# A change to a kernel

A Trainium2 kernel in raw Bass. Each change is traced through the code before it is run; then its result is given, and at the end why.

## The inputs

From the reference program:

~~~python
kernel_name = 'mk_xattn_ffn_d1_seqx_r8_f024b9'
~~~

The reference program's inputs, by name, type and shape:

~~~text
x: float32 [8, 256, 256]
ctx_512: float32 [8, 64, 64]
L0_xattn_Wq: float32 [256, 256]
L0_xattn_Wkv_expand: float32 [512, 64]
L0_xattn_Wout: float32 [256, 256]
L0_ffn_w1: float32 [1024, 256]
L0_ffn_g1: float32 [256]
L0_ffn_w2: float32 [1024, 256]
L0_ffn_g2: float32 [256]
L0_ffn_w3: float32 [256, 1024]
L0_ffn_g3: float32 [1024]
~~~

## The kernel

This version passes the check below. Parts that the changes do not touch are left out, as marked.

~~~python
import concourse.bass as bass
from concourse import mybir
from contextlib import ExitStack
fp32 = mybir.dt.float32
bf16 = mybir.dt.bfloat16
i16 = mybir.dt.int16
ALU = mybir.AluOpType
ACT = mybir.ActivationFunctionType
AX = mybir.AxisListType
P = 128
ROUND = 1.5 * 2.0 ** 23
INT_BIAS = 0x4080
MASKED = -1.0e36
CLIP = 1e-4
def need(engine, semaphore, value):
    if isinstance(value, int) and value <= 0:
        return
    engine.wait_ge(semaphore, value)
def build_program(nc, x_d, xT_d, ctxT_d, wqT_d, wkvT_d, woutT_d, w1T_d, g1_d, w2T_d, g2_d, w3T_d, g3_d, out_d):
    B, S, D = x_d.shape
    L, _, _, SK = ctxT_d.shape
    H = g3_d.shape[0]
    NH = 16
    HD = D // NH
    TB = S // P
    DC = D // P
    HC = H // P
    HPC = NH // DC
    PR = HPC // 2
    BD = TB * D
    NT = B * TB
    WN = H * D // P
    BLK = WN // P
    stack = ExitStack()
    with stack:
        def sb(name, shape, dt=fp32):
            return stack.enter_context(nc.sbuf_tensor(name, shape, dt))
        def bank(name, columns=512):
            return stack.enter_context(nc.psum_tensor(name, [P, columns], fp32))
        def sem(name):
            return stack.enter_context(nc.semaphore(name))
        x_sb = sb("x_sb", [P, NT * D])
        xT = sb("xT", [P, B, DC, S])
        w_in = sb("w_in", [P, 3 * WN])
        g12 = sb("g12", [P, 2, D])
        g3b = sb("g3b", [P, H])
        ident = sb("ident", [P, P])
# ... lines 48 to 65 left out
        neg_half = sb("neg_half", [P, NT])
# ... lines 67 to 83 left out
        w_ath = sb("w_ath", [P, 3])
        w_down = sb("w_down", [P, 1])
        wT = sb("wT", [P, 3 * WN], bf16)
        wide = bank("wide", 2048)
        bank4, bank5, bank6, bank7 = bank("bank4"), bank("bank5"), bank("bank6"), bank("bank7")
        halves = (bank6, bank7)
        down_banks, hT_banks = (bank4, bank7), (bank5, bank6)
# ... lines 91 to 104 left out
        pT_done, pT_ready, pv_done, rT_done, rT_ready, attnT_ready = map(sem, (
            "pT_done", "pT_ready", "pv_done", "rT_done", "rT_ready", "attnT_ready"))
# ... lines 107 to 109 left out
        ln_in, ln_out, ath_steps, ath_ready = map(sem, ("ln_in", "ln_out", "ath_steps", "ath_ready"))
        tanh_ready, tern_ready = sem("tanh_ready"), sem("tern_ready")
        AHEAD = 6
        def from_(b, first):
            return not isinstance(b, int) or b >= first
        def late(b):
            return isinstance(b, int) and AHEAD <= b < B
# ... lines 117 to 126 left out
        rms_eps = sb("rms_eps", [P, 1])
# ... lines 128 to 133 left out
        dq_x = sb("dq_x", [P, B * TB * 2])
        root_x = sb("root_x", [P, B * TB * 2])
        round_c = sb("round_c", [P, 2])
# ... lines 137 to 141 left out
        sum_sq = sb("sum_sq", [P, 2])
        c_h = sb("c_h", [P, 2, H])
        c_max = sb("c_max", [P, 2])
        r_h = sb("r_h", [P, 2])
        ms_h = sb("ms_h", [P, 2])
        bound_x = sb("bound_x", [P, B * TB * 2])
        bound_h = sb("bound_h", [P, 2])
        m_h = sb("m_h", [P, 2])
        rm_h = sb("rm_h", [P, 2])
        qs_h = sb("qs_h", [P, 2])
        dq_h = sb("dq_h", [P, 2])
        q_h = sb("q_h", [P, 2, H])
        hT = sb("hT", [P, 2, HC, P], bf16)
        y = sb("y", [P, 2, D])
        b_bn, b_stats, xc_ready, u_ready, b_ve, b_a, u_max_ready = map(sem, (
            "b_bn", "b_stats", "xc_ready", "u_ready", "b_ve", "b_a", "u_max_ready"))
        fbb_ready, mx_ready, rmx_ready, qsx_ready, dqx_ready, rootx_ready, boundx_ready = map(sem, (
            "fbb_ready", "mx_ready", "rmx_ready", "qsx_ready", "dqx_ready", "rootx_ready", "boundx_ready"))
        qx_ready, xT_done, xqT_ready = map(sem, ("qx_ready", "xT_done", "xqT_ready"))
        up1_done, up2_done, gate_ready, hh_ready, sq_ready, c_ready, cm_ready = map(sem, (
            "up1_done", "up2_done", "gate_ready", "hh_ready", "sq_ready", "c_ready", "cm_ready"))
        bound_ready, w_down_ready, ms_ready, r_ready, mh_ready, rmh_ready, qsh_ready, dqh_ready = map(sem, (
            "bound_ready", "w_down_ready", "ms_ready", "r_ready", "mh_ready", "rmh_ready", "qsh_ready", "dqh_ready"))
        qh_ready, hT_done, hT_ready, down_done, y_ready = map(sem, (
            "qh_ready", "hT_done", "hT_ready", "down_done", "y_ready"))
        stored = (sem("stored_even"), sem("stored_odd"))
        last_c_ready = sem("last_c_ready")
        def low_half(ap):
            return ap.bitcast(bf16).rearrange("p (n two) -> p n two", two=2)[:, :, 0]
        def schedule(engine, slot):
            for T in range(1, 3 * TB):
                slot(T, T % TB, T // TB)
            with engine.Fori(3, B - 2) as j:
                for t in range(TB):
                    slot(TB * j + t, t, j)
            for T in range(NT - 2 * TB, NT + 3):
                slot(T, T % TB, T // TB)
        def live_tile(T):
            return not isinstance(T, int) or 0 <= T < NT
        def last_tile(T):
            return isinstance(T, int) and T == NT - 1
        def tile_cols(b, t, n=D):
            return bass.ds(b * BD + t * D, n)
        with nc.Block() as block:
            @block.sync
            def _(sp):
                def load_x(b0, n):
                    return sp.dma_start(
                        x_sb[:, b0 * BD:(b0 + n) * BD].rearrange("p (n d) -> p n d", d=D),
                        x_d[b0:b0 + n].rearrange("b (t p) d -> p (b t) d", p=P))
                def load_xT(b0, n):
                    return sp.dma_start(xT[:, b0:b0 + n, :, :], xT_d[:, b0:b0 + n, :, :])
                load_xT(0, 1).then_inc(xT0_in, 16)
                sp.dma_start(ctxT[:], ctxT_d).then_inc(ctx_ld, 16)
                load_x(0, 1).then_inc(x0_in, 16)
                def load_w(i, w):
                    sp.dma_start(w_in[:, i * WN:(i + 1) * WN], w).then_inc(w_ld[i], 16)
                load_x(1, 2).then_inc(x12_in, 16)
                load_xT(1, 2).then_inc(xT12_in, 16)
                load_x(3, B - 3).then_inc(x_in, 16)
                for i, w in enumerate((w1T_d, w2T_d, w3T_d)):
                    load_w(i, w)
                sp.dma_start(woutT[:], woutT_d).then_inc(wout_ld, 16)
                load_xT(3, B - 3).then_inc(xT_in, 16)
                sp.dma_start(g12[:, 0, :], g1_d.partition_broadcast(P)).then_inc(g_ld, 16)
                sp.dma_start(g12[:, 1, :], g2_d.partition_broadcast(P)).then_inc(g_ld, 16)
                sp.dma_start(g3b[:], g3_d.partition_broadcast(P)).then_inc(g_ld, 16)
                def store(T, t):
                    need(sp, y_ready, T + 1)
                    sp.dma_start(out_d.rearrange("b s d -> (b s) d")[bass.ds(T * P, P), :],
                                 y[:, t, :]).then_inc(stored[t], 16)
                with sp.Fori(0, B) as j:
                    for t in range(TB):
                        store(TB * j + t, t)
                for t in range(TB):
                    sp.wait_ge(stored[t], 16 * B)
            @block.gpsimd
            def _(pool):
# ... lines 220 to 230 left out
                g.memset(round_c[:, 0:1], ROUND + INT_BIAS)
                g.memset(round_c[:, 1:2], -float(INT_BIAS))
                g.memset(ones[:], 1.0).then_inc(const_set, 1)
                pool.wait_ge(ones_set, 4)
                g.affine_select(out=ident[:], in_=ident[:], compare_op=ALU.is_equal, fill=0.0, base=0,
                                pattern=[[-1, P]], channel_multiplier=1).then_inc(ident_set, 1)
                g.affine_select(out=mask_h[:], in_=mask_h[:], compare_op=ALU.is_ge, fill=MASKED, base=0,
# ... lines 238 to 293 left out
                def log_branch():
# ... lines 295 to 299 left out
                    step(g.tensor_tensor(out=diff, in0=log, in1=diff, op=ALU.add))
                    g.tensor_scalar(w_ath[:], diff, 0.5 / 127, None, ALU.mult).then_inc(ath_ready, 1)
                    pool.wait_ge(ath_ready, 1)
                    g.tensor_scalar(w_down[:], w_ath[:, 2:3], CLIP / 127, None, ALU.mult).then_inc(w_down_ready, 1)
                def half_sums(b):
                    need(pool, sums_ready, b)
                    for t in range(TB):
                        need(pool, probs_ready, 2 * b + t + 1)
                        e = probs[:, t, :].rearrange("p (n h k) -> p n h k", h=2, k=SK // 2)
                        last = g.tensor_tensor(out=half_sum[:, t, :, :], in0=e[:, :, 0, :], in1=e[:, :, 1, :],
                                               op=ALU.add)
                    last.then_inc(half_ready, 1)
# ... lines 312 to 322 left out
                def token_scale(b):
                    need(pool, rmx_ready, b + 1)
                    need(pool, fbb_ready, b + 1)
                    need(pool, qx_ready, 2 * b)
                    for t in range(TB):
                        last = g.tensor_scalar(qs_x[:, t, :], rm_x[:, t, :], 127.0, fb_bound[:, t:t + 1], ALU.mult, ALU.min)
                    last.then_inc(qsx_ready, 1)
                def scaled(b):
                    need(pool, xc_ready, b + 1)
                    need(pool, qx_ready, 2 * b)
                    for t in range(TB):
                        last = g.tensor_tensor(out=u[:, t, :, :],
                                               in0=xc[:, t, :].unsqueeze(1).to_broadcast([P, 2, D]),
                                               in1=g12[:], op=ALU.mult)
                    last.then_inc(u_ready, 1)
                def iteration(j):
                    if from_(j, 3):
                        token_scale(j - 3)
                    if from_(j, 1):
                        values(j)
                    if from_(j, 2):
                        factor(j - 2)
                    if live(j + 2):
                        keys(j + 2)
                    if from_(j, 2):
                        scaled(j - 2)
                    if live(j + 1):
                        half_sums(j + 1)
                def gained(T, t):
                    need(pool, hh_ready, T + 1)
                    g.tensor_tensor(out=c_h[:, t, :], in0=hh[:, t, :], in1=g3b[:], op=ALU.mult).then_inc(c_ready, 1)
                def scales(T, t, b):
                    now, before = slice(t, t + 1), slice(1 - t, 2 - t)
                    if live_tile(T - 1):
                        need(pool, cm_ready, T)
                        need(pool, bound_ready, T)
                    if live_tile(T):
                        need(pool, sq_ready, T + 1)
                        g.tensor_tensor(out=ms_h[:, now], in0=sum_sq[:, now], in1=rms_eps[:],
                                        op=ALU.add).then_inc(ms_ready, 1)
                    if live_tile(T - 1):
                        g.tensor_scalar(m_h[:, before], c_max[:, before], bound_h[:, before], 127.0, ALU.mult,
                                        ALU.max).then_inc(mh_ready, 1)
                    if live_tile(T):
                        need(pool, ms_ready, T + 1)
                        g.tensor_tensor(out=r_h[:, now], in0=ms_h[:, now], in1=neg_half[:, 0:1],
                                        op=ALU.pow).then_inc(r_ready, 1)
                    if live_tile(T - 1):
                        need(pool, mh_ready, T)
                        need(pool, y_ready, T - 2)
                        g.tensor_tensor(out=dq_h[:, before], in0=m_h[:, before], in1=w_down[:],
                                        op=ALU.mult).then_inc(dqh_ready, 1)
                    if live_tile(T):
                        need(pool, r_ready, T + 1)
                        need(pool, boundx_ready, b + 1)
                        g.tensor_tensor(out=bound_h[:, now], in0=r_h[:, now], in1=bound_x[:, bass.ds(2 * T + 1, 1)],
                                        op=ALU.mult).then_inc(bound_ready, 1)
                def slot(T, t, b):
                    if live_tile(T) and not last_tile(T):
                        gained(T, t)
                    if t == 0 and late(b + AHEAD):
                        factor(b + AHEAD)
                        scaled(b + AHEAD)
                    scales(T, t, b)
                    if t == 1 and late(b + AHEAD):
                        token_scale(b + AHEAD)
                half_sums(0)
# ... lines 390 to 404 left out
                scaled(5)
                token_scale(5)
                slot(0, 0, 0)
                schedule(pool, slot)
            @block.tensor
            def _(pe):
                def transpose(out, in_, n=P):
                    return nc.tensor.matmul(out, in_, ident[0:n, 0:n], is_transpose=True, start=True, stop=True)
# ... lines 413 to 501 left out
                def transposed(bank_, q, n):
                    return nc.tensor.matmul(bank_[:].bitcast(bf16)[:, n * P:(n + 1) * P], low_half(q), ident_h[:],
                                            is_transpose=True, start=True, stop=True)
                def tokens_T(b, bank_):
                    need(pe, xqT_ready, b)
                    for t in range(TB):
                        need(pe, qx_ready, 2 * b + t + 1)
                        for w in range(2):
                            for c in range(DC):
                                last = transposed(bank_, q_x[:, t, w, c * P:(c + 1) * P], (t * 2 + w) * DC + c)
                    last.then_inc(xT_done, 1)
# ... lines 513 to 516 left out
                def iteration(j):
                    if live(j + 1):
                        scores(j + 1)
                    if j == 0:
                        pe.wait_ge(v_set, 2)
                    probs_T(j, 0)
                    if j == 0:
                        values_of(6, bank5)
                    if from_(j, 3):
                        need(pe, rT_ready, j)
                        tokens_T(j - 3, bank5)
                    if from_(j, 1):
                        project(j - 1)
                    probs_T(j, 1)
                    if j == 0:
                        pe.wait_ge(v_set, 4)
                    if j == 1:
                        weight_sum()
                        pe.wait_ge(ws_ready, 1)
                    if from_(j, 3):
                        need(pe, xqT_ready, j - 2)
                    if live(j + 2):
                        query(j + 2)
                    weigh(j)
                    recip_T(j)
# ... lines 542 to 548 left out
                def xqT_cols(T, n):
                    return xqT[:].rearrange("p t n k -> p (t n k)")[:, bass.ds((T * 2 * DC + n) * P, P)]
                def up(T, t, b, w):
                    if w == 0:
                        need(pe, xqT_ready, b + 1)
                        need(pe, gate_ready, T)
                    else:
                        need(pe, hh_ready, T)
                    w_cols = wT[:, w * WN:(w + 1) * WN].rearrange("p (c h) -> p c h", c=DC)
                    for n in range(H // 512):
                        for c in range(DC):
                            last = nc.tensor.matmul(wide[:, (w * 2 + n) * 512:(w * 2 + n + 1) * 512],
                                                    xqT_cols(T, w * DC + c), w_cols[:, c, n * 512:(n + 1) * 512],
                                                    start=(c == 0), stop=(c == DC - 1))
                    last.then_inc((up1_done, up2_done)[w], 1)
                def hidden_T(T, t):
                    need(pe, qh_ready, T + 1)
                    need(pe, hT_ready, T - 1)
                    for n in range(HC):
                        last = transposed(hT_banks[t], q_h[:, t, n * P:(n + 1) * P], n)
                    last.then_inc(hT_done, 1)
                def down(T, t):
                    need(pe, hT_ready, T + 1)
                    if isinstance(T, int) and T in (1, 3):
                        pe.wait_ge(xqT_ready, AHEAD + 1 + T // 2)
                    need(pe, y_ready, T - 1)
                    w_cols = wT[:, 2 * WN:3 * WN].rearrange("p (n d) -> p n d", d=D)
                    for n in range(HC):
                        last = nc.tensor.matmul(down_banks[t][:, 0:D], hT[:, t, n, :], w_cols[:, n, :],
                                                start=(n == 0), stop=(n == HC - 1))
                    last.then_inc(down_done, 1)
                def slot(T, t, b):
                    if live_tile(T + 1):
                        up(T + 1, 1 - t, b + t, 1)
                    if live_tile(T + 2):
                        up(T + 2, t, b + 1, 0)
                    if live_tile(T - 2):
                        down(T - 2, t)
                    if live_tile(T - 1):
                        hidden_T(T - 1, 1 - t)
                    if t == 0 and late(b + AHEAD - 1) and b > 0:
                        need(pe, y_ready, 2 * (b - 1))
                        tokens_T(b + AHEAD - 1, bank7)
                need(pe, shifted, 2 * B)
                up(0, 0, 0, 0)
                up(0, 0, 0, 1)
# ... lines 595 to 601 left out
                slot(0, 0, 0)
                project(7)
                tokens_T(5, bank7)
                need(pe, bank4_free, B)
                schedule(pe, slot)
            @block.scalar
            def _(act):
                a = nc.scalar
# ... lines 610 to 618 left out
                def recip_widen(b):
                    need(act, recip_ready, b + 1)
                    a.copy(recip_w[:].rearrange("p t (n d) -> p (t n) d", d=HD),
                           recip[:].rearrange("p t n -> p (t n)").unsqueeze(2).to_broadcast(
                               [P, TB * NH, HD])).then_inc(recip_wide, 1)
                def recip_T_copy(b):
                    need(act, rT_done, b + 1)
                    a.copy(recipT[:].rearrange("p c s -> p (c s)"), bank5[:]).then_inc(rT_ready, 1)
# ... lines 627 to 655 left out
                def quantise(b):
                    need(act, u_ready, b + 1)
                    need(act, qsx_ready, b + 1)
                    need(act, xT_done, b)
                    for t in range(TB):
                        for w in range(2):
                            last = a.activation(q_x[:, t, w, :], u[:, t, w, :], ACT.Identity,
                                                scale=qs_x[:, t, w:w + 1], bias=round_c[:, 0:1])
                        last.then_inc(qx_ready, 1)
                def tokens_T_copy(b, bank_):
                    need(act, xT_done, b + 1)
                    n = TB * 2 * DC * P
                    a.activation(xqT[:].rearrange("p t n k -> p (t n k)")[:, bass.ds(b * n, n)], bank_[:].bitcast(i16),
                                 ACT.Identity, bias=round_c[:, 1:2]).then_inc(xqT_ready, 1)
                def iteration(j):
                    if from_(j, 2):
                        recip_T_copy(j - 1)
                    if from_(j, 3):
                        quantise(j - 3)
                    recip_widen(j)
                    probs_T_copy(j, 0)
                    if from_(j, 3):
                        tokens_T_copy(j - 3, bank5)
                    if live(j + 1):
                        exponentials(j + 1, 0)
                    probs_T_copy(j, 1)
                    if live(j + 1):
                        exponentials(j + 1, 1)
                    if live(j + 2):
                        query_copy(j + 2)
# ... lines 686 to 714 left out
                def square(T, t, b):
                    need(act, hh_ready, T + 1)
                    need(act, rootx_ready, b + 1)
                    a.activation(sq_junk[:, t, :], hh[:, t, :], ACT.Square, scale=root_x[:, bass.ds(2 * T + 1, 1)],
                                 accum_out=sum_sq[:, t:t + 1]).then_inc(sq_ready, 1)
                def hidden_T_copy(T, t):
                    need(act, hT_done, T + 1)
                    a.activation(hT[:, t, :, :].rearrange("p n k -> p (n k)"), hT_banks[t][:].bitcast(i16), ACT.Identity,
                                 bias=round_c[:, 1:2]).then_inc(hT_ready, 1)
                def slot(T, t, b):
                    if live_tile(T + 1):
                        silu(T + 1, 1 - t, b + t)
                    if live_tile(T):
                        square(T, t, b)
                    if t == 0 and late(b + AHEAD - 1) and b > 0:
                        quantise(b + AHEAD - 1)
                    if t == 1 and late(b + AHEAD - 1) and b > 0:
                        tokens_T_copy(b + AHEAD - 1, bank7)
                    if live_tile(T - 2):
                        hidden_T_copy(T - 2, t)
                recip_T_copy(5)
                quantise(3)
                recip_widen(6)
# ... lines 738 to 751 left out
                square(0, 0, 0)
                quantise(5)
                tokens_T_copy(5, bank7)
                schedule(act, slot)
            @block.vector
            def _(dve):
                v = nc.vector
# ... lines 759 to 791 left out
                def residual(b):
                    need(dve, wo_done, b + 1)
                    cols = bass.ds(b * BD, BD)
                    v.tensor_tensor(x_sb[:, cols], bank4[:], x_sb[:, cols], ALU.add).then_inc(bank4_free, 1)
                def ternary(i):
                    need(dve, tanh_ready, i + 1)
                    v.tensor_scalar(wT[:, i * WN:(i + 1) * WN], w_in[:, i * WN:(i + 1) * WN], ROUND, ROUND, ALU.add,
                                    ALU.subtract).then_inc(tern_ready, 1)
                dve.wait_ge(ident_set, 1)
                v.tensor_copy(ident_h[:], ident[:]).then_inc(cast_set, 1)
                dve.wait_ge(const_set, 3)
                v.tensor_reduce(out=half_of[:], in_=head_of[:].rearrange("p (r h) -> p h r", h=2), op=ALU.add,
                                axis=AX.X).then_inc(half_of_set, 1)
                dve.wait_ge(wq_summed, 1)
# ... lines 806 to 820 left out
                def measure_sum(b):
                    for t in range(TB):
                        v.bn_stats(fb_bn[:, t, :], x_sb[:, tile_cols(b, t)]).then_inc(b_bn, 1)
                    need(dve, b_bn, 2 * b + 2)
                def aggregate_sum(b):
                    for t in range(TB):
                        last = v.bn_aggr(fb_mv[:, t, :], fb_bn[:, t, :])
                    last.then_inc(b_stats, 1)
# ... lines 829 to 834 left out
                def token_max(b):
                    need(dve, u_ready, b + 1)
                    v.tensor_reduce(out=u_max[:, bass.ds(b * 2 * TB, 2 * TB)].rearrange("p (t w) -> p t w", w=2), in_=u[:],
                                    op=ALU.max, axis=AX.X, apply_absolute_value=True).then_inc(u_max_ready, 1)
# ... lines 839 to 843 left out
                def dequant(b, n):
                    dve.wait_ge(u_max_ready, b + n)
                    dve.wait_ge(b_a, b + n)
                    tiles, cols = slice(b * TB, (b + n) * TB), slice(b * 2 * TB, (b + n) * 2 * TB)
                    v.tensor_tensor(m_x[:, tiles, :], u_max[:, cols].rearrange("p (t w) -> p t w", w=2),
                                    fb_a[:, tiles].unsqueeze(2).to_broadcast([P, n * TB, 2]), ALU.mult).then_inc(mx_ready, n)
                    dve.wait_ge(mx_ready, b + n)
                    v.scalar_tensor_tensor(out=dq_x[:, cols].rearrange("p (t w) -> p t w", w=2), in0=m_x[:, tiles, :],
                                           scalar=CLIP, in1=w_ath[:, 0:2].unsqueeze(1).to_broadcast([P, n * TB, 2]),
                                           op0=ALU.max, op1=ALU.mult).then_inc(dqx_ready, n)
                    dve.wait_ge(dqx_ready, b + n)
                    v.tensor_scalar(root_x[:, cols], dq_x[:, cols], float(H) ** -0.5, None,
                                    ALU.mult).then_inc(rootx_ready, n)
                    v.tensor_scalar(bound_x[:, cols], dq_x[:, cols], 127 / CLIP, None,
                                    ALU.mult).then_inc(boundx_ready, n)
                def iteration(j):
                    front = from_(j, 2)
                    sums(j)
                    if from_(j, 1):
                        divide(j - 1)
                    maximum(j + 1, 0)
                    maximum(j + 1, 1)
                    shift(j + 1, 0)
                    if from_(j, 1):
                        residual(j - 1)
                        need(dve, bank4_free, j)
                    shift(j + 1, 1)
                    if isinstance(j, int) and j == B - 2:
                        divide(j)
                    if from_(j, 1):
                        measure_sum(j - 1)
                    if front:
                        token_max(j - 2)
                    elif from_(j, 1):
                        need(dve, b_bn, 2)
                    if from_(j, 1):
                        aggregate_sum(j - 1)
                        centre(j - 1)
                    if front:
                        token_recip(j - 2)
# ... lines 884 to 909 left out
                iteration(4)
                ternary(2)
                iteration(5)
                dve.wait_ge(ath_ready, 1)
                dequant(0, 4)
                iteration(6)
                def gated(T, t):
                    need(dve, gate_ready, T + 1)
                    need(dve, up2_done, T + 1)
                    v.tensor_tensor(hh[:, t, :], gate[:, t, :], wide[:, H:2 * H], ALU.mult).then_inc(hh_ready, 1)
                def gained(T, t):
                    need(dve, hh_ready, T + 1)
                    v.tensor_tensor(c_h[:, t, :], hh[:, t, :], g3b[:], ALU.mult).then_inc(last_c_ready, 1)
                def quantise_hidden(T, t):
                    need(dve, qsh_ready, T + 1)
                    need(dve, hT_done, T - 1)
                    v.tensor_scalar(q_h[:, t, :], c_h[:, t, :], qs_h[:, t:t + 1], ROUND + INT_BIAS, ALU.mult,
                                    ALU.add).then_inc(qh_ready, 1)
                def hidden_max(T, t):
                    if last_tile(T):
                        dve.wait_ge(last_c_ready, 1)
                    else:
                        need(dve, c_ready, T + 1)
                    v.tensor_reduce(out=c_max[:, t:t + 1], in_=c_h[:, t, :], op=ALU.max, axis=AX.X,
                                    apply_absolute_value=True).then_inc(cm_ready, 1)
                def hidden_recip(T, t):
                    need(dve, cm_ready, T + 1)
                    v.reciprocal(rm_h[:, t:t + 1], c_max[:, t:t + 1]).then_inc(rmh_ready, 1)
                def hidden_scale(T, t):
                    one = slice(t, t + 1)
                    need(dve, rmh_ready, T + 1)
                    need(dve, bound_ready, T + 1)
                    v.tensor_scalar(qs_h[:, one], rm_h[:, one], 127.0, bound_h[:, one], ALU.mult, ALU.min).then_inc(qsh_ready, 1)
                def finish(T, t, b):
                    need(dve, down_done, T + 1)
                    need(dve, dqh_ready, T + 1)
                    need(dve, stored[t], 16 * b)
                    v.scalar_tensor_tensor(out=y[:, t, :], in0=down_banks[t][:, 0:D], scalar=dq_h[:, t:t + 1],
                                           in1=x_sb[:, bass.ds(T * D, D)], op0=ALU.mult,
                                           op1=ALU.add).then_inc(y_ready, 1)
                def slot(T, t, b):
                    front, measured = t == 1 and late(b + AHEAD), t == 0 and late(b + AHEAD) and T > 0
                    a = b + AHEAD
                    if live_tile(T) and not (isinstance(T, int) and T == 0):
                        gated(T, t)
                    if last_tile(T):
                        gained(T, t)
                    if live_tile(T - 1):
                        hidden_max(T - 1, 1 - t)
                    if front:
                        token_max(a)
                        token_recip(a)
                    if measured:
                        measure_sum(a)
                    if live_tile(T - 3):
                        finish(T - 3, 1 - t, b - 2 + t)
                    if measured:
                        aggregate_sum(a)
                    if measured:
                        centre(a)
                    if live_tile(T - 1):
                        hidden_recip(T - 1, 1 - t)
                    if live_tile(T - 1):
                        hidden_scale(T - 1, 1 - t)
                        quantise_hidden(T - 1, 1 - t)
                    if front:
                        dequant(a, 1)
                sums(7)
# ... lines 978 to 988 left out
                slot(0, 0, 0)
                residual(7)
                need(dve, bank4_free, 8)
                schedule(dve, slot)
def _layouts(x, ctx, wq, wkv, wout, w1, g1, w2, g2, w3, g3):
    import numpy as np
    def chunks(w):
        return w.T.reshape(w.shape[1] // P, P, w.shape[0]).transpose(1, 0, 2)
    def by_pair(w):
        return w.reshape(*w.shape[:-1], 4, 2, 32).swapaxes(-2, -3).reshape(w.shape)
    D = x.shape[2]
# ... lines 1000 to 1011 left out
_INS = ["x", "ctx_512", "L0_xattn_Wq", "L0_xattn_Wkv_expand", "L0_xattn_Wout", "L0_ffn_w1", "L0_ffn_g1",
        "L0_ffn_w2", "L0_ffn_g2", "L0_ffn_w3", "L0_ffn_g3"]
def kernel(**inputs):
# ... lines 1015 to 1019 left out
    for name, a in _layouts(*(np.asarray(inputs[name]) for name in _INS)).items():
        a = np.ascontiguousarray(a)
        arrays[f"in_{name}"] = a
        args.append(nc.dram_tensor(f"in_{name}", a.shape, mybir.dt.from_np(a.dtype), kind="ExternalInput").ap())
    out = nc.dram_tensor("out", inputs["x"].shape, fp32, kind="ExternalOutput").ap()
# ... lines 1025 to 1028 left out
~~~

## The check

Each version is built for the chip and then run in the instruction-level simulator with its race detector on. The run must end, and the outputs must be finite and agree with the reference within bounds. A version can fail by a data race, a semaphore race, a deadlock, NaN or inf, wrong values, a read of memory that it has not written, or a refusal by the build. The simulator fills memory that was never written with NaN and refuses most reads of bytes that still belong to an earlier tile. The race detector takes semaphore waits and drains, with what follows from them, as order. Queue order serves between TensorE's matmuls and transposes, except in the row-tile case below; on another engine it does not order a compute instruction's write after an earlier compute instruction's read, whatever the distance. It also counts as data races, when nothing orders them, two engines on one PSUM bank and 32-partition quadrant, reads included; two matmuls from different row tiles of one tiling mode into one bank and quadrant; and two Pool instructions in which different Q7 cores both read or both write the same 16 partitions, the cores being counted from each operand's start partition. A wait on an engine's compute instruction covers its earlier compute instructions. Most reads of SBUF or PSUM bytes last written under another tensor's name are refused, padding included.

## Change 1, to the kernel above

~~~diff
--- before.py
+++ after.py
@@ -3,6 +3,7 @@
 from contextlib import ExitStack
 fp32 = mybir.dt.float32
 bf16 = mybir.dt.bfloat16
+fp16 = mybir.dt.float16
 i16 = mybir.dt.int16
 ALU = mybir.AluOpType
 ACT = mybir.ActivationFunctionType
@@ -10,6 +11,7 @@
 P = 128
 ROUND = 1.5 * 2.0 ** 23
 INT_BIAS = 0x4080
+HALF_ROUND = 1536.0
 MASKED = -1.0e36
 CLIP = 1e-4
 def need(engine, semaphore, value):
@@ -144,14 +146,20 @@
         c_max = sb("c_max", [P, 2])
         r_h = sb("r_h", [P, 2])
         ms_h = sb("ms_h", [P, 2])
-        bound_x = sb("bound_x", [P, B * TB * 2])
-        bound_h = sb("bound_h", [P, 2])
-        m_h = sb("m_h", [P, 2])
+        bound_x = sb("bound_x", [P, NT, 2])
+        bound_h = sb("bound_h", [P, 2, 2])
+        w_least = sb("w_least", [P, 1])
         rm_h = sb("rm_h", [P, 2])
         qs_h = sb("qs_h", [P, 2])
-        dq_h = sb("dq_h", [P, 2])
-        q_h = sb("q_h", [P, 2, H])
-        hT = sb("hT", [P, 2, HC, P], bf16)
+        dq_h = sb("dq_h", [P, 4])
+        q_h = sb("q_h", [P, 2, H], fp16)
+        hT = sb("hT", [P, 2, HC, P], fp16)
+        w3 = sb("w3", [P, WN], fp16)
+        w3_sum = sb("w3_sum", [1, D], fp16)
+        ones_h = sb("ones_h", [P, 1], fp16)
+        minus_h = sb("minus_h", [1, P], fp16)
+        ident_q = sb("ident_q", [P, P], fp16)
+        half_c = sb("half_c", [P, 1])
         y = sb("y", [P, 2, D])
         b_bn, b_stats, xc_ready, u_ready, b_ve, b_a, u_max_ready = map(sem, (
             "b_bn", "b_stats", "xc_ready", "u_ready", "b_ve", "b_a", "u_max_ready"))
@@ -160,26 +168,27 @@
         qx_ready, xT_done, xqT_ready = map(sem, ("qx_ready", "xT_done", "xqT_ready"))
         up1_done, up2_done, gate_ready, hh_ready, sq_ready, c_ready, cm_ready = map(sem, (
             "up1_done", "up2_done", "gate_ready", "hh_ready", "sq_ready", "c_ready", "cm_ready"))
-        bound_ready, w_down_ready, ms_ready, r_ready, mh_ready, rmh_ready, qsh_ready, dqh_ready = map(sem, (
-            "bound_ready", "w_down_ready", "ms_ready", "r_ready", "mh_ready", "rmh_ready", "qsh_ready", "dqh_ready"))
+        bound_ready, w_down_ready, ms_ready, r_ready, rmh_ready, qsh_ready, dqh_ready = map(sem, (
+            "bound_ready", "w_down_ready", "ms_ready", "r_ready", "rmh_ready", "qsh_ready", "dqh_ready"))
         qh_ready, hT_done, hT_ready, down_done, y_ready = map(sem, (
             "qh_ready", "hT_done", "hT_ready", "down_done", "y_ready"))
         stored = (sem("stored_even"), sem("stored_odd"))
         last_c_ready = sem("last_c_ready")
+        hT_in = (sem("hT_in_even"), sem("hT_in_odd"))
+        w3_summed, w3_set, lastT_done, lastT_set = map(sem, (
+            "w3_summed", "w3_set", "lastT_done", "lastT_set"))
+        consts_h, ident_q_set, lastT_set2 = sem("consts_h"), sem("ident_q_set"), sem("lastT_set2")
         def low_half(ap):
             return ap.bitcast(bf16).rearrange("p (n two) -> p n two", two=2)[:, :, 0]
-        def schedule(engine, slot):
-            for T in range(1, 3 * TB):
-                slot(T, T % TB, T // TB)
-            with engine.Fori(3, B - 2) as j:
-                for t in range(TB):
-                    slot(TB * j + t, t, j)
-            for T in range(NT - 2 * TB, NT + 3):
+        def schedule(slot):
+            for T in range(1, NT + 4):
                 slot(T, T % TB, T // TB)
         def live_tile(T):
             return not isinstance(T, int) or 0 <= T < NT
+        def dequantised(b):
+            return max(b + 1, 4)
         def last_tile(T):
-            return isinstance(T, int) and T == NT - 1
+            return T == NT - 1
         def tile_cols(b, t, n=D):
             return bass.ds(b * BD + t * D, n)
         with nc.Block() as block:
@@ -210,9 +219,15 @@
                     need(sp, y_ready, T + 1)
                     sp.dma_start(out_d.rearrange("b s d -> (b s) d")[bass.ds(T * P, P), :],
                                  y[:, t, :]).then_inc(stored[t], 16)
-                with sp.Fori(0, B) as j:
-                    for t in range(TB):
-                        store(TB * j + t, t)
+                def transpose_hidden(T, t):
+                    need(sp, qh_ready, T + 1)
+                    need(sp, down_done, T - 1)
+                    sp.dma_start_transpose(hT[:, t, :, :], q_h[:, t, :]).then_inc(hT_in[t], 16)
+                for T in range(NT + 3):
+                    if T < NT - 1:
+                        transpose_hidden(T, T % TB)
+                    if T >= 3:
+                        store(T - 3, (T - 3) % TB)
                 for t in range(TB):
                     sp.wait_ge(stored[t], 16 * B)
             @block.gpsimd
@@ -231,6 +246,9 @@
                 g.memset(round_c[:, 0:1], ROUND + INT_BIAS)
                 g.memset(round_c[:, 1:2], -float(INT_BIAS))
                 g.memset(ones[:], 1.0).then_inc(const_set, 1)
+                g.memset(half_c[:], HALF_ROUND)
+                g.memset(ones_h[:], 1.0)
+                g.memset(minus_h[:], -HALF_ROUND).then_inc(consts_h, 1)
                 pool.wait_ge(ones_set, 4)
                 g.affine_select(out=ident[:], in_=ident[:], compare_op=ALU.is_equal, fill=0.0, base=0,
                                 pattern=[[-1, P]], channel_multiplier=1).then_inc(ident_set, 1)
@@ -301,6 +319,7 @@
                     g.tensor_scalar(w_ath[:], diff, 0.5 / 127, None, ALU.mult).then_inc(ath_ready, 1)
                     pool.wait_ge(ath_ready, 1)
                     g.tensor_scalar(w_down[:], w_ath[:, 2:3], CLIP / 127, None, ALU.mult).then_inc(w_down_ready, 1)
+                    g.tensor_scalar(w_least[:], w_ath[:, 2:3], CLIP, None, ALU.mult).then_inc(w_down_ready, 1)
                 def half_sums(b):
                     need(pool, sums_ready, b)
                     for t in range(TB):
@@ -350,40 +369,27 @@
                         half_sums(j + 1)
                 def gained(T, t):
                     need(pool, hh_ready, T + 1)
+                    need(pool, qh_ready, T - 1)
                     g.tensor_tensor(out=c_h[:, t, :], in0=hh[:, t, :], in1=g3b[:], op=ALU.mult).then_inc(c_ready, 1)
                 def scales(T, t, b):
-                    now, before = slice(t, t + 1), slice(1 - t, 2 - t)
-                    if live_tile(T - 1):
-                        need(pool, cm_ready, T)
-                        need(pool, bound_ready, T)
-                    if live_tile(T):
-                        need(pool, sq_ready, T + 1)
-                        g.tensor_tensor(out=ms_h[:, now], in0=sum_sq[:, now], in1=rms_eps[:],
-                                        op=ALU.add).then_inc(ms_ready, 1)
-                    if live_tile(T - 1):
-                        g.tensor_scalar(m_h[:, before], c_max[:, before], bound_h[:, before], 127.0, ALU.mult,
-                                        ALU.max).then_inc(mh_ready, 1)
-                    if live_tile(T):
-                        need(pool, ms_ready, T + 1)
-                        g.tensor_tensor(out=r_h[:, now], in0=ms_h[:, now], in1=neg_half[:, 0:1],
-                                        op=ALU.pow).then_inc(r_ready, 1)
-                    if live_tile(T - 1):
-                        need(pool, mh_ready, T)
-                        need(pool, y_ready, T - 2)
-                        g.tensor_tensor(out=dq_h[:, before], in0=m_h[:, before], in1=w_down[:],
-                                        op=ALU.mult).then_inc(dqh_ready, 1)
-                    if live_tile(T):
-                        need(pool, r_ready, T + 1)
-                        need(pool, boundx_ready, b + 1)
-                        g.tensor_tensor(out=bound_h[:, now], in0=r_h[:, now], in1=bound_x[:, bass.ds(2 * T + 1, 1)],
-                                        op=ALU.mult).then_inc(bound_ready, 1)
+                    now = slice(t, t + 1)
+                    need(pool, sq_ready, T + 1)
+                    g.tensor_tensor(out=ms_h[:, now], in0=sum_sq[:, now], in1=rms_eps[:], op=ALU.add).then_inc(ms_ready, 1)
+                    need(pool, ms_ready, T + 1)
+                    g.tensor_tensor(out=r_h[:, now], in0=ms_h[:, now], in1=neg_half[:, 0:1], op=ALU.pow).then_inc(r_ready, 1)
+                    need(pool, r_ready, T + 1)
+                    need(pool, boundx_ready, 2 * dequantised(b))
+                    need(pool, dqh_ready, T - 1)
+                    g.tensor_tensor(out=bound_h[:, t, :], in0=r_h[:, now].to_broadcast([P, 2]), in1=bound_x[:, T, :],
+                                    op=ALU.mult).then_inc(bound_ready, 1)
                 def slot(T, t, b):
                     if live_tile(T) and not last_tile(T):
                         gained(T, t)
                     if t == 0 and late(b + AHEAD):
                         factor(b + AHEAD)
                         scaled(b + AHEAD)
-                    scales(T, t, b)
+                    if live_tile(T):
+                        scales(T, t, b)
                     if t == 1 and late(b + AHEAD):
                         token_scale(b + AHEAD)
                 half_sums(0)
@@ -405,7 +411,7 @@
                 scaled(5)
                 token_scale(5)
                 slot(0, 0, 0)
-                schedule(pool, slot)
+                schedule(slot)
             @block.tensor
             def _(pe):
                 def transpose(out, in_, n=P):
@@ -561,34 +567,47 @@
                                                     xqT_cols(T, w * DC + c), w_cols[:, c, n * 512:(n + 1) * 512],
                                                     start=(c == 0), stop=(c == DC - 1))
                     last.then_inc((up1_done, up2_done)[w], 1)
-                def hidden_T(T, t):
+                def sum_w3():
+                    pe.wait_ge(consts_h, 1)
+                    need(pe, rT_ready, B)
+                    for n in range(HC):
+                        last = nc.tensor.matmul(bank5[0:1, 0:D], ones_h[:], w3[:, n * D:(n + 1) * D],
+                                                start=(n == 0), stop=(n == HC - 1))
+                    last.then_inc(w3_summed, 1)
+                def last_hidden_T(T, t):
                     need(pe, qh_ready, T + 1)
-                    need(pe, hT_ready, T - 1)
+                    pe.wait_ge(ident_q_set, 1)
                     for n in range(HC):
-                        last = transposed(hT_banks[t], q_h[:, t, n * P:(n + 1) * P], n)
-                    last.then_inc(hT_done, 1)
+                        last = nc.tensor.matmul(bank5[:].bitcast(fp16)[:, n * P:(n + 1) * P], q_h[:, t, n * P:(n + 1) * P],
+                                                ident_q[:], is_transpose=True, start=True, stop=True)
+                    last.then_inc(lastT_done, 1)
                 def down(T, t):
-                    need(pe, hT_ready, T + 1)
-                    if isinstance(T, int) and T in (1, 3):
-                        pe.wait_ge(xqT_ready, AHEAD + 1 + T // 2)
+                    if last_tile(T):
+                        pe.wait_ge(lastT_set, 1)
+                        pe.wait_ge(lastT_set2, 1)
+                    else:
+                        need(pe, hT_in[t], 16 * (T // 2 + 1))
+                    if T == 0:
+                        pe.wait_ge(w3_set, 1)
+                    if T == 1:
+                        pe.wait_ge(xqT_ready, AHEAD)
                     need(pe, y_ready, T - 1)
-                    w_cols = wT[:, 2 * WN:3 * WN].rearrange("p (n d) -> p n d", d=D)
                     for n in range(HC):
-                        last = nc.tensor.matmul(down_banks[t][:, 0:D], hT[:, t, n, :], w_cols[:, n, :],
-                                                start=(n == 0), stop=(n == HC - 1))
-                    last.then_inc(down_done, 1)
+                        nc.tensor.matmul(down_banks[t][:, 0:D], hT[:, t, n, :], w3[:, n * D:(n + 1) * D],
+                                         start=(n == 0), stop=False)
+                    nc.tensor.matmul(down_banks[t][:, 0:D], minus_h[:], w3_sum[:],
+                                     start=False, stop=True).then_inc(down_done, 1)
                 def slot(T, t, b):
                     if live_tile(T + 1):
                         up(T + 1, 1 - t, b + t, 1)
                     if live_tile(T + 2):
                         up(T + 2, t, b + 1, 0)
-                    if live_tile(T - 2):
-                        down(T - 2, t)
-                    if live_tile(T - 1):
-                        hidden_T(T - 1, 1 - t)
+                    if live_tile(T - 3):
+                        down(T - 3, 1 - t)
+                    if last_tile(T - 1):
+                        last_hidden_T(T - 1, 1 - t)
                     if t == 0 and late(b + AHEAD - 1) and b > 0:
-                        need(pe, y_ready, 2 * (b - 1))
-                        tokens_T(b + AHEAD - 1, bank7)
+                        tokens_T(b + AHEAD - 1, hT_banks[b % 2])
                 need(pe, shifted, 2 * B)
                 up(0, 0, 0, 0)
                 up(0, 0, 0, 1)
@@ -602,8 +621,9 @@
                 slot(0, 0, 0)
                 project(7)
                 tokens_T(5, bank7)
+                sum_w3()
                 need(pe, bank4_free, B)
-                schedule(pe, slot)
+                schedule(slot)
             @block.scalar
             def _(act):
                 a = nc.scalar
@@ -717,21 +737,28 @@
                     need(act, rootx_ready, b + 1)
                     a.activation(sq_junk[:, t, :], hh[:, t, :], ACT.Square, scale=root_x[:, bass.ds(2 * T + 1, 1)],
                                  accum_out=sum_sq[:, t:t + 1]).then_inc(sq_ready, 1)
-                def hidden_T_copy(T, t):
-                    need(act, hT_done, T + 1)
-                    a.activation(hT[:, t, :, :].rearrange("p n k -> p (n k)"), hT_banks[t][:].bitcast(i16), ACT.Identity,
-                                 bias=round_c[:, 1:2]).then_inc(hT_ready, 1)
+                def quantise_hidden(T, t):
+                    need(act, qsh_ready, T + 1)
+                    need(act, hT_in[t], 16 * (T // 2))
+                    a.activation(q_h[:, t, :], c_h[:, t, :], ACT.Identity, scale=qs_h[:, t:t + 1],
+                                 bias=half_c[:]).then_inc(qh_ready, 1)
+                def last_T_copy(t):
+                    act.wait_ge(lastT_done, 1)
+                    a.copy(hT[:, t, 0:HC // 2, :].rearrange("p n k -> p (n k)"),
+                           bank5[:].bitcast(fp16)[:, 0:H // 2]).then_inc(lastT_set, 1)
                 def slot(T, t, b):
                     if live_tile(T + 1):
                         silu(T + 1, 1 - t, b + t)
                     if live_tile(T):
                         square(T, t, b)
+                    if live_tile(T - 1):
+                        quantise_hidden(T - 1, 1 - t)
+                    if last_tile(T - 1):
+                        last_T_copy(1 - t)
                     if t == 0 and late(b + AHEAD - 1) and b > 0:
                         quantise(b + AHEAD - 1)
                     if t == 1 and late(b + AHEAD - 1) and b > 0:
-                        tokens_T_copy(b + AHEAD - 1, bank7)
-                    if live_tile(T - 2):
-                        hidden_T_copy(T - 2, t)
+                        tokens_T_copy(b + AHEAD - 1, hT_banks[b % 2])
                 recip_T_copy(5)
                 quantise(3)
                 recip_widen(6)
@@ -752,7 +779,9 @@
                 square(0, 0, 0)
                 quantise(5)
                 tokens_T_copy(5, bank7)
-                schedule(act, slot)
+                act.wait_ge(w3_summed, 1)
+                a.copy(w3_sum[:], bank5[0:1, 0:D]).then_inc(w3_set, 1)
+                schedule(slot)
             @block.vector
             def _(dve):
                 v = nc.vector
@@ -795,10 +824,11 @@
                     v.tensor_tensor(x_sb[:, cols], bank4[:], x_sb[:, cols], ALU.add).then_inc(bank4_free, 1)
                 def ternary(i):
                     need(dve, tanh_ready, i + 1)
-                    v.tensor_scalar(wT[:, i * WN:(i + 1) * WN], w_in[:, i * WN:(i + 1) * WN], ROUND, ROUND, ALU.add,
-                                    ALU.subtract).then_inc(tern_ready, 1)
+                    v.tensor_scalar(w3[:] if i == 2 else wT[:, i * WN:(i + 1) * WN], w_in[:, i * WN:(i + 1) * WN],
+                                    ROUND, ROUND, ALU.add, ALU.subtract).then_inc(tern_ready, 1)
                 dve.wait_ge(ident_set, 1)
                 v.tensor_copy(ident_h[:], ident[:]).then_inc(cast_set, 1)
+                v.tensor_copy(ident_q[:], ident[:]).then_inc(ident_q_set, 1)
                 dve.wait_ge(const_set, 3)
                 v.tensor_reduce(out=half_of[:], in_=head_of[:].rearrange("p (r h) -> p h r", h=2), op=ALU.add,
                                 axis=AX.X).then_inc(half_of_set, 1)
@@ -854,7 +884,10 @@
                     dve.wait_ge(dqx_ready, b + n)
                     v.tensor_scalar(root_x[:, cols], dq_x[:, cols], float(H) ** -0.5, None,
                                     ALU.mult).then_inc(rootx_ready, n)
-                    v.tensor_scalar(bound_x[:, cols], dq_x[:, cols], 127 / CLIP, None,
+                    v.tensor_scalar(bound_x[:, tiles, 0], dq_x[:, cols].rearrange("p (t w) -> p t w", w=2)[:, :, 1],
+                                    127 / CLIP, None, ALU.mult).then_inc(boundx_ready, n)
+                    dve.wait_ge(boundx_ready, 2 * b + n)
+                    v.tensor_scalar(bound_x[:, tiles, 1], bound_x[:, tiles, 0], w_down[:], None,
                                     ALU.mult).then_inc(boundx_ready, n)
                 def iteration(j):
                     front = from_(j, 2)
@@ -910,7 +943,7 @@
                 iteration(4)
                 ternary(2)
                 iteration(5)
-                dve.wait_ge(ath_ready, 1)
+                dve.wait_ge(w_down_ready, 2)
                 dequant(0, 4)
                 iteration(6)
                 def gated(T, t):
@@ -919,12 +952,12 @@
                     v.tensor_tensor(hh[:, t, :], gate[:, t, :], wide[:, H:2 * H], ALU.mult).then_inc(hh_ready, 1)
                 def gained(T, t):
                     need(dve, hh_ready, T + 1)
+                    need(dve, qh_ready, T - 1)
                     v.tensor_tensor(c_h[:, t, :], hh[:, t, :], g3b[:], ALU.mult).then_inc(last_c_ready, 1)
-                def quantise_hidden(T, t):
-                    need(dve, qsh_ready, T + 1)
-                    need(dve, hT_done, T - 1)
-                    v.tensor_scalar(q_h[:, t, :], c_h[:, t, :], qs_h[:, t:t + 1], ROUND + INT_BIAS, ALU.mult,
-                                    ALU.add).then_inc(qh_ready, 1)
+                def last_T_copy(t):
+                    dve.wait_ge(lastT_done, 1)
+                    v.tensor_copy(hT[:, t, HC // 2:HC, :].rearrange("p n k -> p (n k)"),
+                                  bank5[:].bitcast(fp16)[:, H // 2:H]).then_inc(lastT_set2, 1)
                 def hidden_max(T, t):
                     if last_tile(T):
                         dve.wait_ge(last_c_ready, 1)
@@ -939,39 +972,46 @@
                     one = slice(t, t + 1)
                     need(dve, rmh_ready, T + 1)
                     need(dve, bound_ready, T + 1)
-                    v.tensor_scalar(qs_h[:, one], rm_h[:, one], 127.0, bound_h[:, one], ALU.mult, ALU.min).then_inc(qsh_ready, 1)
+                    need(dve, qh_ready, T - 1)
+                    v.tensor_scalar(qs_h[:, one], rm_h[:, one], 127.0, bound_h[:, t, 0:1], ALU.mult, ALU.min).then_inc(qsh_ready, 1)
+                def hidden_worth(T, t):
+                    one = slice(t, t + 1)
+                    need(dve, y_ready, T - 3)
+                    v.tensor_scalar(dq_h[:, T % 4:T % 4 + 1], c_max[:, one], bound_h[:, t, 1:2], w_least[:], ALU.mult,
+                                    ALU.max).then_inc(dqh_ready, 1)
                 def finish(T, t, b):
                     need(dve, down_done, T + 1)
                     need(dve, dqh_ready, T + 1)
                     need(dve, stored[t], 16 * b)
-                    v.scalar_tensor_tensor(out=y[:, t, :], in0=down_banks[t][:, 0:D], scalar=dq_h[:, t:t + 1],
+                    v.scalar_tensor_tensor(out=y[:, t, :], in0=down_banks[t][:, 0:D], scalar=dq_h[:, T % 4:T % 4 + 1],
                                            in1=x_sb[:, bass.ds(T * D, D)], op0=ALU.mult,
                                            op1=ALU.add).then_inc(y_ready, 1)
                 def slot(T, t, b):
                     front, measured = t == 1 and late(b + AHEAD), t == 0 and late(b + AHEAD) and T > 0
                     a = b + AHEAD
-                    if live_tile(T) and not (isinstance(T, int) and T == 0):
+                    if live_tile(T) and T > 0:
                         gated(T, t)
                     if last_tile(T):
                         gained(T, t)
                     if live_tile(T - 1):
                         hidden_max(T - 1, 1 - t)
+                        hidden_recip(T - 1, 1 - t)
+                    if live_tile(T - 1):
+                        hidden_scale(T - 1, 1 - t)
+                        hidden_worth(T - 1, 1 - t)
                     if front:
                         token_max(a)
                         token_recip(a)
                     if measured:
                         measure_sum(a)
-                    if live_tile(T - 3):
-                        finish(T - 3, 1 - t, b - 2 + t)
+                    if last_tile(T - 1):
+                        last_T_copy(1 - t)
+                    if live_tile(T - 4):
+                        finish(T - 4, t, b - 2)
                     if measured:
                         aggregate_sum(a)
                     if measured:
                         centre(a)
-                    if live_tile(T - 1):
-                        hidden_recip(T - 1, 1 - t)
-                    if live_tile(T - 1):
-                        hidden_scale(T - 1, 1 - t)
-                        quantise_hidden(T - 1, 1 - t)
                     if front:
                         dequant(a, 1)
                 sums(7)
@@ -989,7 +1029,7 @@
                 slot(0, 0, 0)
                 residual(7)
                 need(dve, bank4_free, 8)
-                schedule(dve, slot)
+                schedule(slot)
 def _layouts(x, ctx, wq, wkv, wout, w1, g1, w2, g2, w3, g3):
     import numpy as np
     def chunks(w):
~~~

### Trace

1. The diff, hunk by hunk.
- Adds `fp16` and `HALF_ROUND = 1536.0`.
- SBUF: `bound_x` [P, NT, 2], `bound_h` [P, 2, 2], `dq_h` [P, 4], `q_h` and `hT` in fp16; new `w_least`, `w3`, `w3_sum`, `ones_h`, `minus_h`, `ident_q`, `half_c`; `m_h` removed.
- Semaphores: `mh_ready` removed; `hT_in` pair, `w3_summed`, `w3_set`, `lastT_done`, `lastT_set`, `lastT_set2`, `consts_h`, `ident_q_set` added. `schedule` unrolled for T = 1..NT+3; `dequantised(b)`.
- SP: `transpose_hidden` DMA transpose `q_h` to `hT`, interleaved with `store`.
- Pool: three memsets, `w_least`, a `qh_ready` wait in `gained`, `scales` rewritten.
- PE: `sum_w3` and `last_hidden_T` into `bank5`; `down` with an extra matmul, moved to T-3; `tokens_T` into `hT_banks[b % 2]`.
- ACT: `quantise_hidden`, `last_T_copy` (first half of `bank5`), copy of `w3_sum` from `bank5`.
- DVE: `ternary(2)` writes `w3`; `ident_q`; two-step `bound_x`; `last_T_copy` (second half of `bank5`); `hidden_worth`; `finish` at T-4.

2. Sizes. `need(dve, bank4_free, 8)` sits beside `need(pe, bank4_free, B)`, so B = 8. `stored` has two members indexed by t, so TB = 2 and NT = 16. `wide` has 2048 columns for two w, and `gated` reads `wide[:, H:2 * H]`, so H = 1024, HC = 8. `residual` adds `bank4[:]` (512 columns) to BD columns, so D = 256 and WN = 2048. SBUF: `q_h` shrinks by 4 KiB per partition, `w3` adds 4 KiB, the rest adds under 2 KiB. Growth is small.

3. Legality. The transpose DMA is issued from SP, has a 2-byte dtype, 128 partitions and an SBUF destination; the Trainium skill, "DMA: Bandwidth & Descriptors", lists these as its conditions. Only SP transposes, so there is one stream. How the builder maps a [P, 1024] source onto a [P, 8, 128] destination is not printed. The PE transpose writes fp16 with unit step and runs of 128 from aligned starts. `hidden_worth` has two fp32 pointer scalars. `boundx_ready` reaches 16. No refusal is visible in the printed lines.

4. `boundx_ready`. `dequant(0, 4)` raises it to 4, waits `2*0+4`, then raises it to 8. A later `dequant(a, 1)` with a = 6 starts from 12, goes to 13, waits 13, ends at 14. The calls for 4 and 5 lie in lines left out. Pool waits `2 * dequantised(b)`: 8 for b = 0..3, 14 for b = 6, 16 for b = 7. These match the full counts. `w_down` is read after `dve.wait_ge(w_down_ready, 2)`, which also covers `w_least` and, through Pool order, `w_ath`.

5. Constants. Is `half_c` ordered before ACT reads it? The `consts_h` increment on the third memset covers the earlier two. PE waits `consts_h` in `sum_w3`, and ACT waits `w3_summed` before `schedule`; its first `quantise_hidden(0)` is in slot 1. Closed by `act.wait_ge(w3_summed, 1)`. `w3` is read by `sum_w3` after `ternary(2)`: DVE runs `ternary(2)` before `iteration(6)`, and PE has waited `shifted` 2B earlier, whose producer `shift` is partly left out.

6. `bank5` early in the tail. `sum_w3` waits `rT_ready >= 8`, so the last `recip_T_copy` has read the bank. ACT then reads `bank5[0:1, 0:D]` and raises `w3_set`. In PE's slot, `late(b+5) and b > 0` gives b = 1 and b = 2: T = 2 writes `bank6` with batch 6, T = 4 writes `bank5` with batch 7. Does the T = 4 write overtake the `w3_sum` copy? `down(0)` runs in slot 3 and holds `pe.wait_ge(w3_set, 1)`, ahead of slot 4. ACT reads with t = 1, b = 1 and 2 from the same `hT_banks[b % 2]`, under `xT_done` 7 and 8. `bank7` is last read by `tokens_T_copy(5)`, the sixth `xqT_ready`, and `down(1)` waits for 6. Earlier readers of `bank6` are left out.

7. `q_h` and `hT` rotation. ACT `quantise_hidden(T)` waits `hT_in[t] >= 16*(T//2)`. T = 0, 1 need nothing; T = 2 needs 16, the DMA of tile 0; T = 15 needs 112 on the odd semaphore, tiles 1..13, seven DMAs. SP for tile T waits `qh_ready` T+1 and `down_done` T-1, so `down(T-2)` has read `hT[:, t]`. Because that `down` waited on the previous DMA of the same parity, each semaphore has one DMA in flight. PE waits `16*(T//2+1)`: T = 14 needs 128, eight even DMAs 0..14.

8. Any cycle? SP order at T = 5: transpose 5, store 2. Store 2 needs `y_ready` 3, from `finish(2)` in DVE slot 6, which needs `down(2)` (PE slot 5, DMA 2, already issued) and `stored[0] >= 16` (finish(T-4, t, b-2) with b = 3: store 0, issued). Transpose 6 needs `qh_ready` 7, ACT slot 7, and `down(4)`, PE slot 7, which needs `y_ready` 3. `down(15)` is in PE slot 18 and waits on copies made in slot 16; `finish(15)` is in slot 19 = NT+3. `hidden_worth(T)` waits `y_ready` T-3, `finish(T-4)`, issued one slot before. All waits point backwards.

9. The last tile. PE slot 16 runs `last_hidden_T(15, 1)`: eight transposes fill 1024 fp16 columns, 2048 bytes, the whole of `bank5`, on 128 partitions, then `lastT_done` goes to 1. The bank's prior reader, `tokens_T_copy(7)`, is covered by `up` waiting `xqT_ready` 8. `hT[:, 1]` is free: `down(13)` is issued earlier in the same PE slot, and the wait on `lastT_done` covers it.

10. The two copies out of `bank5`. ACT slot 16: `act.wait_ge(lastT_done, 1)`, then `a.copy` of `bank5[:].bitcast(fp16)[:, 0:H // 2]`. DVE slot 16: `dve.wait_ge(lastT_done, 1)`, then `tensor_copy` of `[:, H // 2:H]`. Bytes 0..1023 and 1024..2047 of one bank, all four quadrants. Does DVE wait on ACT's copy? Its prior waits in that slot are `last_c_ready`, `cm_ready`, `rmh_ready`, `bound_ready` 16, `qh_ready` 14, `y_ready` 12 and `lastT_done`. The last follows `qh_ready` 16, the ACT instruction just before the copy, not the copy. `lastT_set` is waited on only by PE in `down(15)`. Does ACT wait on DVE's copy? `lastT_set2` too is waited on only by PE. The Trainium skill, "PSUM — Partial Sum Buffer", states that a ScalarE read and a VectorE read of one bank and quadrant collide, even on disjoint columns, and the check counts two engines on one bank and quadrant as a data race, reads included. Both copies are released by the same increment, and no semaphore orders them.

11. Values. fp16 has unit spacing in [1024, 2048), so 1536 + x with |x| ≤ 127 rounds to an integer. The extra matmul subtracts 1536 times the column sums of `w3`, at most 1024 in size and exact in fp16; totals stay below 2^24. `max(c*bound*w*CLIP/127, w*CLIP)` equals the old `max(c*bound, 127)*w_down`. `c_h`, `qs_h` and `bound_h` rewrites are held by `qh_ready` T-1 and `dqh_ready` T-1.

12. Weighing. The build rules appear met, the counts agree, no cycle is found and the arithmetic is exact. The unordered ACT and DVE reads of `bank5` in step 10 lack an ordering on every schedule and come at tile 15, before any output is compared. An unseen builder refusal of the transpose shape would come earlier but is not shown by the printed lines. The forecast is a data race, a PSUM bank conflict on `bank5`.

Verdict before the run: it fails with a data race (chance of passing: 5 in 100).

### Result

The version failed with a data race.

~~~text
PsumBankConflict: PSUM bank conflict (core 0): Activation READ(bank5) and the earlier DVE READ(bank5) both use PSUM bank 5, partitions 0-31, and nothing orders them: the earlier instruction is DVE instruction #291 and engine Activation is only synchronized with DVE instructions through #289.
Prior Instruction I-2724 : DVE TensorCopy wait:S[lastT_done]>=1 out=[dt.float16@hT_set+1536:[[2048, 128], [1, 512]]] in=[dt.float16@bank5_set+512:[[1024, 128], [1, 512]]]  update:S[lastT_set2]++1
Current Instruction I-2084 : ACT TensorCopy wait:S[lastT_done]>=1 out=[dt.float16@hT_set+1024:[[2048, 128], [1, 512]]] in=[dt.float16@bank5_set:[[1024, 128], [1, 512]]]  update:S[lastT_set]++1
~~~

## Trying a fix

Step 10 found this: the message's DVE #291 and the Activation copy, both released by `lastT_done`, read `bank5` unordered; Activation is synchronized with DVE only through #289. One copy can wait for the other. Making DVE wait on `lastT_set` reuses an existing increment and keeps both halves.

~~~diff
--- before.py
+++ after.py
@@ -956,5 +956,5 @@
                     v.tensor_tensor(c_h[:, t, :], hh[:, t, :], g3b[:], ALU.mult).then_inc(last_c_ready, 1)
                 def last_T_copy(t):
-                    dve.wait_ge(lastT_done, 1)
+                    dve.wait_ge(lastT_set, 1)
                     v.tensor_copy(hT[:, t, HC // 2:HC, :].rearrange("p n k -> p (n k)"),
                                   bank5[:].bitcast(fp16)[:, H // 2:H]).then_inc(lastT_set2, 1)
~~~

`lastT_set` rises after ACT's read, and ACT itself waited on `lastT_done`, so DVE is ordered after both the transposes and that read. ACT needs `qsh_ready` 16, which DVE raises earlier in slot 16, and `hT_in[1]` 112 and `lastT_done`, which need nothing after DVE's copy, so no cycle forms. PE still waits for both copies. The remaining risk is a fault after this point, in `down(15)`, the last `finish` calls or the output values, which the first failure could have hidden. Chance of passing: 85 in 100.

The patched version passed the check.

The run confirms that the wait orders the two reads of `bank5` and that `down(15)`, the last `finish` calls and the outputs pass after it; the patched version was not run on a chip. The patch cures the fault and keeps both halves, but gives up the overlap of the two copies. Making ACT wait on `lastT_set2` instead is another place to mend, untried.

## Why change 1 failed

The deciding rule comes from the Trainium skill, "PSUM — Partial Sum Buffer": two engines on one bank and 32-partition quadrant collide, read against read and on disjoint columns too. A chip can meet this fault: where the two reads overlap in time, that page reports an error status and mostly wrong data for the colliding readers. Before the change these transposes had one reading engine, ACT in `hidden_T_copy`, so its own reads could not collide.

The trace in hindsight. Step 10 decided it, by the right cause. Steps 4 (the `dequant` calls for batches 4 and 5), 5 (the `shifted` wait ordering `w3`) and 6 (earlier readers of `bank6`) rested on left-out lines. Step 3 left open how `dma_start_transpose` maps its shapes; the failing run reached simulation, so the build accepts that DMA. The patched version keeps those lines and passes, which settles these doubts and the arithmetic of step 11 for the simulator only. No second fault showed.

To carry over. When two engines access PSUM, as in an evacuation split between ScalarE and VectorE, check that the accesses lie in different banks or quadrants, or that waits order one after the other; disjoint columns of one bank are not enough, even for two reads.
